# A change to a kernel

A Trainium2 kernel in raw Bass. Each change is traced through the code before it is run; then its result is given, and at the end why.

## The inputs

From the reference program:

~~~python
kernel_name = 'mk_conv_seq_d2_conv_nchw96_r2_7472c2'
~~~

The reference program's inputs, by name, type and shape:

~~~text
x: float32 [8, 48, 96, 96]
L0_conv_w_f: float32 [192, 96, 3, 3]
L0_conv_b_f: float32 [192]
L0_conv_w_b: float32 [192, 96, 3, 3]
L0_conv_b_b: float32 [192]
L0_conv_w_proj: float32 [48, 96]
L0_conv_gamma: float32 [48]
L0_conv_beta: float32 [48]
L1_conv_w_pw1: float32 [288, 48]
L1_conv_bn1_g: float32 [288]
L1_conv_bn1_b: float32 [288]
L1_conv_bn1_m: float32 [288]
L1_conv_bn1_v: float32 [288]
L1_conv_w_dw: float32 [288, 1, 3, 3]
L1_conv_bnd_g: float32 [288]
L1_conv_bnd_b: float32 [288]
L1_conv_bnd_m: float32 [288]
L1_conv_bnd_v: float32 [288]
L1_conv_w_pw2: float32 [48, 288]
L1_conv_bn2_g: float32 [48]
L1_conv_bn2_b: float32 [48]
L1_conv_bn2_m: float32 [48]
L1_conv_bn2_v: float32 [48]
L1_conv_w_mask: float32 [1, 48]
L1_conv_b_mask: float32 [1]
L1_conv_w_sal: float32 [288, 48]
L1_conv_b_sal: float32 [288]
~~~

## The kernel

This version passes the check below. Parts that the changes do not touch are left out, as marked.

~~~python
from contextlib import ExitStack
import numpy as np
import concourse.bass as bass
from concourse import mybir
F32 = mybir.dt.float32
F32R = mybir.dt.float32r
I32 = mybir.dt.int32
BF16 = mybir.dt.bfloat16
ACT = mybir.ActivationFunctionType
ALU = mybir.AluOpType
AX = mybir.AxisListType
B, C, H, W = 8, 48, 96, 96
HB = B // 2
HC = 48
HID = 288
P = 128
LO, HI = 0, 64
# ... lines 18 to 20 left out
HG = 96
NG = HID // HG
TOPK = 144
EPS = 1e-5
S1, T1, TAP, SD, TD, W2, NPAR = 0, 1, 2, 11, 12, 13, 64
UNITS = 3
UC = 64
# ... lines 28 to 32 left out
KEPT = 3
KEPT_PX = 2 * B * W
CONSTS = 3 * P + HG + 2 * UNITS * UC
ROW_B = B
P_IMAGES = (0, 4, 1, 5, 2, 6)
D_UNITS = (ROW_B, 3, 7)
D_IMAGES = D_UNITS[1:]
GROUPS = (0, 1, 3, 2)
W_A = 0
W_B = W_A + HB * P
W_DG = W_B + HB * 32
W_P2 = W_DG + len(P_IMAGES) * 9 * 32
FOLDED = 2 + 64
W_D2 = W_P2 + len(P_IMAGES) * 2 * FOLDED
W_B2 = W_D2 + len(D_IMAGES) * 64
W_PRM = W_B2 + 2 * P
W_PRB = W_PRM + 13 * (B + 1)
W_ZT = W_PRB + 4
WCOLS = W_ZT + 1
H1_PX = (CH + 2) * WP
SHARED = max(2 * KEPT * KEPT_PX, WCOLS + 5 * H1_PX + CPX)
def carved(shared, at, *shape):
# ... lines 55 to 57 left out
    flat = shared[:, at:at + size]
# ... lines 59 to 63 left out
def at_least(eng, sem, value):
    if not isinstance(value, int) or value > 0:
        eng.wait_ge(sem, value)
def recurrence(nc, x_steps, w_gates, w_kinds, h_rows, x_lanes, x_parts, x_copied, h_kept, w_proj, wp, wp_loaded):
    STEPS = H
    SETS = 8
    FULL = B * WP
    XC = 16
    XR = C - XC
    KEEP = 40.0
    with ExitStack() as ctx:
        def sb(name, shape, dt=F32):
            return ctx.enter_context(nc.sbuf_tensor(name, shape, dt))
        def sem(name):
            return ctx.enter_context(nc.semaphore(name))
# ... lines 79 to 84 left out
        state = [sb(f"state{e}", [P, 2, B, WP], F32R) for e in range(2)]
        x_both = [sb(f"x_both{e}", [P, B, WP], F32R) for e in range(2)]
        x_taps = [sb(f"x_taps{e}", [P, B, WP], F32R) for e in range(2)]
        x_last = [sb(f"x_last{e}", [P, B, WP], F32R) for e in range(2)]
        x_raw = [sb(f"x_raw{e}", [P, B, W]) for e in range(2)]
# ... lines 90 to 92 left out
        sig_o = [sb(f"sig_o{e}", [P, B, W]) for e in range(2)]
        h_new = [sb(f"h_new{e}", [P, B, W]) for e in range(2)]
# ... lines 95 to 141 left out
        def _(sp):
            def load_raw(t, e):
                for d in range(2):
                    a = x_steps[t, HI * d + XC:HI * d + C]
                    twice = bass.AP(tensor=a.tensor, offset=a.offset, ap=[[B * W, XR], [0, 2], [1, B * W]])
# ... lines 147 to 150 left out
            def shift(e):
                high = [x_both[e][HI * d:HI * d + HI:2].bitcast(F32).rearrange("p b w -> p (b w)") for d in range(2)]
                for d, a in enumerate(high):
                    own = x_taps[e][HI * d:HI * d + HI].bitcast(F32).rearrange("p b w -> p (b w)")[:, 0:FULL - 2]
                    two = bass.AP(tensor=a.tensor, offset=a.offset, ap=[a.ap[0], [1, 2], [1, FULL - 2]])
                    sp.dma_start(own, two).then_inc(taps_in[e], 16)
                for d, a in enumerate(high):
                    own = x_last[e][HI * d:HI * d + XR].bitcast(F32).rearrange("p b w -> p (b w)")
                    sp.dma_start(own, a).then_inc(last_in[e], 16)
            def store_h(i, e):
                for d in range(2):
                    two = i if d == 0 else i * -1 + (H // 2 - 1)
                    own = slice(HI * d, HI * d + HI)
                    row = e if d == 0 else 1 - e
                    if isinstance(two, int) and not KEPT <= two < H // 2 - KEPT:
                        to = h_kept[own, two if two < KEPT else two - H // 2 + 2 * KEPT, row]
                    else:
                        to = h_rows[two, own, row]
                    sp.dma_start(to, h_new[e][own]).then_inc(h_stored[e], 16)
# ... lines 170 to 214 left out
        def _(pe):
            pe.wait_ge(w_high_ready, 2)
            pe.wait_ge(ones_ready, 2)
            def product(p, d, m, w, n, moving, start=False, stop=False):
                own = slice(HI * d, HI * d + HI)
                return nc.tensor.matmul(gates[p][d][:, m, 0:NH], w[own, n, m, :], moving[own], start=start, stop=stop)
            def body(i, first, last):
                for e in range(2):
                    for p in range(2):
# ... lines 224 to 227 left out
                        at_least(pe, so_ready, q - 1)
# ... lines 229 to 260 left out
        def _(act):
# ... lines 262 to 264 left out
            nc.scalar.activation(w_part[:, 0, 0:1], state[0][:, 0, 0, 0:1].bitcast(F32), ACT.Copy)
            for d in range(2):
                act.wait_ge(w_loaded[d], 176)
            for part in (slice(4, 8), slice(0, 4)):
                nc.scalar.activation(w_high[:, part], w_raw[:, part], ACT.Copy).then_inc(w_high_ready, 1)
# ... lines 270 to 292 left out
        def _(dve):
# ... lines 294 to 302 left out
            def cast_x(u, e, loaded):
                dve.wait_ge(raw_in[e], loaded)
                nc.vector.tensor_copy(x_both[e][:, :, 1:1 + W], x_raw[e][:]).then_inc(x_cast, 1)
            def finish_x(u, e):
                dve.wait_ge(x_cast, u + 1)
                nc.vector.scalar_tensor_tensor(x_both[e][:, :, 1:1 + W], x_both[e][:, :, 1:1 + W].bitcast(F32), minus[:, 0:1],
                                               x_raw[e][:], ALU.mult, ALU.add).then_inc(x_ready, 1)
# ... lines 310 to 323 left out
            nc.vector.tensor_scalar(w_part[:], w_high[:, 7].bitcast(F32), kinds[:, 1:2], None, ALU.mult).then_inc(w_part_ready, 1)
            nc.vector.tensor_tensor(w_low[:, 4:7], w_raw[:, 4:7], w_high[:, 4:7].bitcast(F32), ALU.subtract).then_inc(w_low_ready, 1)
            dve.wait_ge(w_part_ready, 1)
            nc.vector.scalar_tensor_tensor(w_low[:, 7], w_raw[:, 7], kinds[:, 0:1], w_part[:], ALU.mult, ALU.add).then_inc(w_low_ready, 1)
# ... lines 328 to 333 left out
            def body(i, first, last):
                for e in range(2):
                    for p in range(2):
# ... lines 337 to 343 left out
                        nc.vector.tensor_tensor(f_c[p][:], sig_f[p][:], cell[p][:], ALU.mult).then_inc(fc_ready, 1)
# ... lines 345 to 347 left out
                        nc.vector.tensor_tensor(i_g[p][:], sig_i[p][:], tanh_g[p][:], ALU.mult).then_inc(ig_ready, 1)
                        dve.wait_ge(fc_ready, q + 1)
                        dve.wait_ge(ig_ready, q + 1)
                        nc.vector.tensor_tensor(cell[p][:], f_c[p][:], i_g[p][:], ALU.add).then_inc(cell_ready, 1)
                        dve.wait_ge(tc_ready, q + 1)
                        dve.wait_ge(so_ready, q + 1)
                        if p == 0:
                            if not (last and e == 1):
                                dve.wait_ge(next_in[e], 32 * (i + 1))
                            at_least(dve, h_stored[e], 32 * i)
                        nc.vector.tensor_tensor(h_new[e][:, halves(p)], sig_o[e][:, halves(p)], tanh_c[p][:],
                                                ALU.mult).then_inc(h_ready, 1)
# ... lines 360 to 364 left out
        def _(pool):
# ... lines 366 to 391 left out
            zeros = bass.AP(tensor=none.tensor, offset=none.offset, ap=[[0, 2], [1, 16 * B * W]])
# ... lines 393 to 400 left out
def projection(nc, h_rows, h_kept, wp, wp_loaded, y, stats):
    ROWS, BUFS = 2, 4
# ... lines 403 to 406 left out
    with ExitStack() as ctx:
        def sem(name):
            return ctx.enter_context(nc.semaphore(name))
        h_in = [ctx.enter_context(nc.sbuf_tensor(f"h_in{n}", [P, ROWS, B, W], F32)) for n in range(BUFS)]
# ... lines 411 to 414 left out
        def pair_at(i, n):
            if isinstance(i, int) and BUFS * i + n < HERE:
                place = BUFS * i + n
                return place if place < KEPT else place - HERE + H // 2
# ... lines 419 to 439 left out
        def _(pe):
            pe.wait_ge(wp_loaded, 16)
            def body(i):
                for k in range(TURN):
# ... lines 444 to 450 left out
                    at_least(pe, row_kept, TURN * (i - 1) + k + 1)
# ... lines 452 to 463 left out
                                         ps[:, k, 0:NH].rearrange("p (b r w) -> p b r w", b=HB, r=1),
                                         ACT.Identity).then_inc(row_kept, 1)
            turns(act, body)
        @block.vector
        def _(dve):
            def body(i):
                for k in range(TURN):
                    dve.wait_ge(row_kept, TURN * i + k + 1)
                    nc.vector.bn_stats(stats[:, bass.ds(row_at(i, k) * 6, 6)],
                                       y[:, :, bass.ds(row_at(i, k), 1), :]).then_inc(row_measured, 1)
# ... lines 474 to 480 stand in the diff
    BLOCK = 512
    BLOCKS = PX // BLOCK
    with ExitStack() as ctx:
        def sb(name, shape, dt=F32):
            return ctx.enter_context(nc.sbuf_tensor(name, shape, dt))
        def sem(name):
            return ctx.enter_context(nc.semaphore(name))
        pairing = sb("pairing", [P, P])
        nv = sb("nv", [P, 4, 8])
        half_stat = sb("half_stat", [P, 2])
# ... lines 491 to 496 left out
        x_in = [carved(shared, n * PART, PART) for n in range(BUFS)]
# ... lines 498 to 505 left out
        ident, ones = cst[:, P:2 * P], cst[:, 2 * P:3 * P]
        before = cst[:, 3 * P:3 * P + HG]
        sal = sb("sal", [HG, NG, B])
        spread = [sb(f"spread{n}", [HG, NG, HG]) for n in range(2)]
        above = sb("above", [HG, NG, B])
        chosen = sb("chosen", [HG, NG, B])
        scratch = sb("scratch", [HG, NG, HID])
        most = sb("most", [HG, 1])
        scales = sb("scales", [C, C])
        ps_s = ctx.enter_context(nc.psum_tensor("ps_s", [P, NG, B], F32))
        ps_b = [ctx.enter_context(nc.psum_tensor(f"ps_b{n}", [P, 512], F32)) for n in range(2)]
        ps_p = ctx.enter_context(nc.psum_tensor("ps_p", [P, NG, B], F32))
# ... lines 518 to 524 stand in the diff
        d, t = [0], [0]
        marks = {}
        def load(sp, i):
            sp.dma_start(x_in[i % BUFS][:], x_parts[i]).then_inc(x_loaded[i % BUFS], 16)
        def own(i):
            return y[:, i % HB].rearrange("p r w -> p (r w)")[:, i // HB * PART:(i // HB + 1) * PART]
        @block.sync
        def _(sp):
            sp.dma_start(pairing[:], consts[:, 0:P]).then_inc(pairing_loaded, 16)
            sp.dma_start(nv[:], norms).then_inc(nv_loaded, 16)
            sp.wait_ge(x_copied, 16 * 4 * PARTS)
# ... lines 536 to 549 left out
            for pair in range(HB):
                sp.dma_start(mask_rows[:, pair].rearrange("h (j x) -> j h x", x=BLOCK),
                             masks[32 * pair:32 * pair + BLOCKS]).then_inc(masks_stored, 16)
        @block.vector
        def _(dve):
# ... lines 555 to 561 left out
            then(nc.vector.scalar_tensor_tensor(moments[:, 1:2], half_stat[:, 0:1], half_stat[:, 0:1],
                                                half_stat[:, 1:2], ALU.mult, ALU.add))
# ... lines 564 to 568 left out
            nc.vector.tensor_scalar(ratio[:, 0:1], half_stat[:, 0:1], half_stat[:, 0:1], -1.0, ALU.mult,
                                    ALU.mult).then_inc(side_step, 1)
            dve.wait_ge(side_step, 2)
            then(nc.vector.tensor_tensor(nv[:, 0, 7:8], ratio[:, 0:1], half_stat[:, 1:2], ALU.add))
            then(nc.vector.tensor_scalar(tmp[:], nv[:, 0, :], EPS, None, ALU.add))
            dve.wait_ge(rooted, 1)
            then(nc.vector.reciprocal(ratio[:], root[:]))
            then(nc.vector.tensor_tensor(ratio[:], ratio[:], tmp[:], ALU.mult))
            then(nc.vector.tensor_tensor(ratio[:], ratio[:], root[:], ALU.add))
            then(nc.vector.tensor_scalar(root[:], ratio[:], 0.5, None, ALU.mult))
            then(nc.vector.reciprocal(ratio[:], root[:]))
            then(nc.vector.tensor_tensor(folded[:, 0, :], ratio[:], nv[:, 1, :], ALU.mult))
            nc.vector.tensor_tensor(tmp[:], folded[:, 0, :], nv[:, 3, :], ALU.mult).then_inc(side_step, 1)
            dve.wait_ge(side_step, 3)
            then(nc.vector.tensor_tensor(folded[:, 1, :], nv[:, 2, :], tmp[:], ALU.subtract))
            dve.wait_ge(mask_loaded, 48)
            nc.vector.tensor_scalar(limit[:, 1:2], limit[:, 0:1], -1.0, None, ALU.mult).then_inc(limit_ready, 1)
            for i in range(PARTS):
                dve.wait_ge(relued, i + 1)
                dve.wait_ge(x_loaded[i % BUFS], 16 * (i // BUFS) + 16)
                at = own(i)
                nc.vector.scalar_tensor_tensor(at, at, 1.0, x_in[i % BUFS][:], ALU.mult, ALU.add,
                                               accum_out=part_sums[:, i:i + 1]).then_inc(added, 1)
            dve.wait_ge(added, PARTS)
            nc.vector.tensor_reduce(sums[:], part_sums[:].rearrange("p (n b) -> p b n", b=HB), AX.X, ALU.add).then_inc(sums_ready, 1)
            def do(ins, wait=True):
                d[0] += 1
                ins.then_inc(dve_did, 1)
                if wait:
                    dve.wait_ge(dve_did, d[0])
            dve.wait_ge(loaded, 80)
            nc.vector.tensor_scalar(scales[:], ident[0:C, 0:C], folded[0:C, 0, 6:7], None, ALU.mult).then_inc(scales_ready, 1)
            for g in range(NG):
# ... lines 602 to 616 stand in the diff
                for g in range(NG):
                    do(nc.vector.tensor_scalar(scratch[:, g, :], ps_b[b % 2][0:HG, 0:HID], sal[:, g, b:b + 1], 0.0,
                                               ALU.is_gt, ALU.add, accum_out=above[:, g, b:b + 1]), False)
                marks["counted", b] = d[0]
            dve.wait_ge(dve_did, d[0])
            do(nc.vector.tensor_scalar(chosen[:], above[:], float(TOPK), None, ALU.is_lt))
            marks["chosen"] = d[0]
# ... lines 624 to 629 stand in the diff
            do(nc.vector.tensor_reduce(most[:], ps_t[0:HG], AX.X, ALU.max))
            dve.wait_ge(scales_spread, 1)
            for g in range(NG):
                nc.vector.tensor_tensor(par[:, g, W2:W2 + C], par[:, g, W2:W2 + C], ps_z[0:HG], ALU.mult).then_inc(w2_scaled, 1)
            dve.wait_ge(w2_scaled, NG)
            do(nc.vector.tensor_scalar(passes[0:1, 0:1], most[0:1], float(TOPK), 1.0, ALU.is_gt, ALU.add))
        @block.scalar
        def _(act):
            act.wait_ge(step, 6)
            nc.scalar.activation(root[:], tmp[:], ACT.Sqrt).then_inc(rooted, 1)
            act.wait_ge(step, 13)
            for i in range(PARTS):
                at = own(i)
                nc.scalar.activation(at, at, ACT.Relu, bias=folded[:, 1, 7:8],
                                     scale=folded[:, 0, 7:8]).then_inc(relued, 1)
            act.wait_ge(pe_did, 1)
# ... lines 646 to 651 stand in the diff
            pe.wait_ge(step, 3)
            nc.tensor.matmul(ps, pairing[:], moments[:], start=True, stop=True).then_inc(averaged, 1)
            pe.wait_ge(mask_loaded, 48)
            def block_of(j, pairs):
                for pair in pairs:
                    for half in range(2):
                        lanes = slice(64 * half, 64 * half + 64)
                        mm = nc.tensor.matmul(logits[32 * pair:32 * pair + 32, half, :], w_one[lanes, 31 - j:63 - j],
                                              y[lanes, pair].rearrange("p r w -> p (r w)")[:, BLOCK * j:BLOCK * (j + 1)],
                                              start=(j == 0), stop=(j == BLOCKS - 1), skip_group_check=True)
# ... lines 662 to 670 left out
            def did(mm, name):
                mm.then_inc(pe_did, 1)
                t[0] += 1
                assert t[0] == marks_pe(*name), name
            pe.wait_ge(loaded, 80)
            pe.wait_ge(sums_ready, 1)
            for g in range(NG):
                for half in range(2):
                    mm = nc.tensor.matmul(ps_s[0:HG, g, HB * half:HB * half + HB], ws[:, half, g, :], sums[:],
                                          start=(g == 0 and half == 0), stop=(g == NG - 1 and half == 1),
                                          skip_group_check=True)
            did(mm, ("sal", 0))
# ... lines 683 to 689 stand in the diff
                    ("spread", b))
                if b < 3:
                    block_of(BLOCKS - 3 + b, (2, 3))
            pe.wait_ge(dve_did, marks["chosen"])
            first = True
            for g in range(NG):
                for k in range(g + 1):
                    nc.tensor.matmul(ps_p[0:HG, g, :], (before if k == g else ones)[0:HG, 0:HG], chosen[:, k, :],
                                     start=first, stop=(g == NG - 1 and k == g), skip_group_check=True)
                    first = False
            for g in range(NG):
                mm = nc.tensor.matmul(ps_t[0:HG, :], ones[0:HG, 0:HG], chosen[:, g, :], start=(g == 0), stop=(g == NG - 1))
            did(mm, ("places", 0))
        @block.gpsimd
        def _(pool):
            nc.gpsimd.memset(w_one[:], 0.0).then_inc(one_clear, 1)
def marks_pe(what, n):
    if what == "sal":
        return 1
    if what == "spread":
# ... lines 710 to 716 stand in the diff
        def sb(name, shape, dt=F32):
# ... lines 718 to 729 stand in the diff
        ps_tail = ctx.enter_context(nc.psum_tensor("ps_tail", [P, 512], F32))
# ... lines 731 to 738 stand in the diff
            return bass.AP(tensor=ap.tensor, offset=ap.offset, ap=[ap.ap[0], [0, count]] + list(ap.ap[1:]))
        @block.sync
        def _(sp):
            n = sp.value_load(passes[0:1, 0:1], min_val=1, max_val=2)
            with sp.If(n > 1):
                sp.wait_ge(cleared, 2)
# ... lines 745 to 750 stand in the diff
        def _(pool):
            def program(q):
                nc.gpsimd.memset(tile(q)[:, W_B:W_B + HB * 32], 0.0)
                nc.gpsimd.memset(tile(q)[:, W_P2:W_PRM], 0.0).then_inc(cleared, 1)
            program(0)
            n = pool.value_load(passes[0:1, 0:1], min_val=1, max_val=2)
            with pool.If(n > 1):
                program(1)
        @block.tensor
        def _(pe):
            def program(q):
                for k, b in enumerate(ORDER):
                    pair, half = b % HB, b // HB
                    if half == 0:
                        pe.wait_ge(onehot_ready, (B + 1) * q + k + 2)
                        at_least(pe, w1_copied, HB * q + pair - 1)
                        for g in range(NG):
                            for h in range(2):
                                mm = nc.tensor.matmul(ps_w[pair % 2][64 * h:64 * h + 64, 0:TOPK], w1[:, g, :],
# ... lines 770 to 783 stand in the diff
                                                  par[:, g, :], start=(g == 0), stop=(g == NG - 1), skip_group_check=True)
                    mm.then_inc(gathered, 1)
                at_least(pe, last_copied, q)
                pe.wait_ge(onehot_ready, (B + 1) * (q + 1))
                for turn in range(2):
                    for g in range(NG):
                        for i in range(HB):
                            lane = 32 * ((i + 2 * turn) % HB)
                            mm = nc.tensor.matmul(ps_tail[lane:lane + 32, NPAR * turn:NPAR * (turn + 1)],
                                                  onehot_b[:, g, i, :, :], par[:, g, :],
                                                  start=(g == 0), stop=(g == NG - 1), skip_group_check=True)
                mm.then_inc(tail_gathered, 1)
            n = pe.value_load(passes[0:1, 0:1], min_val=1, max_val=2)
            program(0)
            with pe.If(n > 1):
                program(1)
        @block.scalar
        def _(act):
            def program(q):
                act.wait_ge(cleared, q + 1)
                for pair in range(HB):
                    act.wait_ge(w1_gathered, HB * q + pair + 1)
                    got = ps_w[pair % 2]
                    nc.scalar.activation(tile(q)[:, W_A + P * pair:W_A + P * (pair + 1)], got[:, 0:P], ACT.Copy)
                    for half in range(2):
# ... lines 809 to 830 stand in the diff
                    one.then_inc(onehot_ready, 1)
                dve.wait_ge(onehot_ready, (B + 1) * q + B)
                for g in range(NG):
                    one = nc.vector.tensor_copy(onehot_b[:, g].rearrange("p i h k -> p h i k"),
                                                onehot[:, g, :, P:TOPK].rearrange("p (h i) k -> p h i k", h=2))
                one.then_inc(onehot_ready, 1)
                dve.wait_ge(cleared, q + 1)
                for k, b in enumerate(ORDER):
                    dve.wait_ge(gathered, B * q + k + 1)
                    got = ps_q[k % 2]
# ... lines 841 to 855 stand in the diff
                        taps = bass.AP(tensor=col.tensor, offset=col.offset, ap=list(col.ap) + [[0, 32]])
                        to = W_DG + 32 * 9 * u
                        nc.vector.tensor_tensor(w[:, to:to + 32 * 9].rearrange("p (t k) -> p t k", t=9),
                                                repeated(ident32[:], 9), taps, ALU.mult).then_inc(diagonal, 1)
                    else:
                        u = D_IMAGES.index(b)
                        nc.vector.tensor_copy(w[:, W_D2 + 64 * u:W_D2 + 64 * u + C], got[:, W2:W2 + C]).then_inc(copied_out, 1)
                dve.wait_ge(tail_gathered, q + 1)
                nc.vector.tensor_copy(w[:, W_PRM + 13 * B:W_PRM + 13 * B + 13], ps_tail[:, 0:W2])
                for turn in range(2):
                    for half in range(2):
                        to = W_B2 + P * turn + 64 * half
                        nc.vector.tensor_scalar(w[:, to:to + C], ps_tail[:, NPAR * turn + W2:NPAR * turn + W2 + C],
                                                half_of[:, half:half + 1], None, ALU.mult)
                for x in range(2):
                    for h in range(2):
                        own = slice(64 * h, 64 * h + 64)
                        turn = x ^ h
                        nc.vector.tensor_copy(w[own, W_PRB + 2 * x:W_PRB + 2 * x + 2],
                                              ps_tail[own, NPAR * turn + SD:NPAR * turn + TD + 1])
                if q == 0:
                    nc.vector.tensor_copy(w[:, W_ZT:W_ZT + 1], folded[:, 1, 6:7]).then_inc(last_copied, 1)
                else:
                    nc.vector.memset(w[:, W_ZT:W_ZT + 1], 0.0).then_inc(last_copied, 1)
            program(0)
            n = dve.value_load(passes[0:1, 0:1], min_val=1, max_val=2)
            with dve.If(n > 1):
                program(1)
def bottleneck(nc, shared, y, out_lanes, packs, passes, mask_rows, masks_stored):
    NP, ND, NZ = len(P_IMAGES) // 2, len(D_UNITS), len(GROUPS)
    JOBS = 9
    with ExitStack() as ctx:
        def sb(name, shape, dt=F32):
            return ctx.enter_context(nc.sbuf_tensor(name, shape, dt))
        def sem(name):
            return ctx.enter_context(nc.semaphore(name))
        mask = sb("mask", [P, CPX], BF16)
        wt = carved(shared, 0, WCOLS)
        h1 = [carved(shared, WCOLS + H1_PX * n, CH + 2, WP) for n in range(5)] + [sb("h1_5", [P, CH + 2, WP])]
        h1p, h1d = h1[0:4], h1[4:6]
        acc = [sb(f"acc{n}", [P, CPX]) for n in range(ND)]
        h2p = [carved(shared, WCOLS + 5 * H1_PX, 2, NH)] + [sb(f"h2p{n}", [P, 2, NH]) for n in (1, 2)]
# ... lines 898 to 913 left out
        def par(unit, col):
# ... lines 915 to 940 left out
        def pair_of(b, c):
            return NP * c + P_IMAGES.index(b) // 2
        def h1_of(b, c):
            if b in P_IMAGES:
                return h1p[P_IMAGES.index(b) % 2 + 2 * (pair_of(b, c) % 2)]
            return h1d[(ND * c + D_UNITS.index(b)) % 2]
        def over_passes(eng, one_pass):
            one_pass(0)
            n = eng.value_load(passes[0:1, 0:1], min_val=1, max_val=2)
# ... lines 950 to 953 left out
        def _(sp):
# ... lines 955 to 972 left out
            npass = sp.value_load(passes[0:1, 0:1], min_val=1, max_val=2)
            with sp.If(npass > 1):
                sp.wait_ge(out_added, 16 * (ALL_Z - 1))
                sp.wait_ge(late_added, 16)
                sp.dma_start(wt[:], packs).then_inc(w_in, 16)
# ... lines 978 to 980 left out
        def _(pe):
            def one_pass(o):
                J, D, PU, Z = ALL_JOBS * o, ALL_D * o, ALL_P * o, ALL_Z * o
                def begin(j, bank):
                    if j not in (1, 2):
                        at_least(pe, relu1_done, 2 * (J + j) + bank)
                def pw1(c, pair, r):
                    j = job(c, pair, r)
                    lo, hi, _ = span(c, r)
                    for half in range(2):
                        own = slice(64 * half, 64 * half + 64)
                        begin(j, half)
                        mm = nc.tensor.matmul(bank_of(j, half)[:, 0:(hi - lo) * W], wt[own, W_A + P * pair:W_A + P * (pair + 1)],
                                              y[own, pair, lo:hi, :], start=True, stop=True)
                    mm.then_inc(pw1_done, 1)
                def pw1_b(c):
                    for r in range(2):
                        lo, hi, _ = span(c, r)
                        begin(job_b(c), r)
                        for pair in range(HB):
                            mm = nc.tensor.matmul(bank_of(job_b(c), r)[32 * pair:32 * pair + 32, 0:(hi - lo) * W],
                                                  wt[:, W_B + 32 * pair:W_B + 32 * (pair + 1)],
                                                  y[:, pair, lo:hi, :], start=True, stop=True)
                    mm.then_inc(pw1_done, 1)
                def taps(c, k, these):
# ... lines 1006 to 1009 left out
                    for tap in these:
                        dy, dx = divmod(tap, 3)
                        for m in range(2):
                            for x in range(2):
                                to = W_DG + 32 * (9 * (2 * k + x) + tap)
                                for i in range(2):
                                    for b in range(2):
                                        own = slice(64 * i + 32 * b, 64 * i + 32 * b + 32)
                                        lane = 64 * m + 32 * (b ^ x)
                                        mm = nc.tensor.matmul(psd[lane:lane + 32, 2 * x + i, 0:NH], wt[own, to:to + 32],
                                                              h1p[2 * (s % 2) + x][own, dy + 4 * m:dy + 4 * m + 4, dx:dx + W],
                                                              start=(tap == 0), stop=(tap == 8), skip_group_check=True)
                    if these[-1] == 8:
                        mm.then_inc(taps_done, 1)
                def pw2(c, g):
                    n, pair = group(c, g), GROUPS[g]
# ... lines 1026 to 1030 left out
                    if pair < NP:
                        s = NP * c + pair
                        pe.wait_ge(relu2p_done, 2 * (PU + s) + 3)
                        for i in range(2):
                            for half in range(2):
                                for m in range(2):
                                    own = slice(64 * m, 64 * m + 64)
                                    to = W_P2 + FOLDED * (2 * (2 * pair + half) + i) + 2
                                    mm = nc.tensor.matmul(to_sums[64 * half:64 * half + 64, m, 0:NH], wt[own, to:to + 64],
                                                          h2p[(2 * s + half) % 3][own, i, :], start=(i == 0), stop=False,
                                                          skip_group_check=True)
                        mm.then_inc(h2p_read, 1)
                    else:
                        pe.wait_ge(relu2_done, D + ND * c + D_UNITS.index(pair + HB) + 2)
                        for m in range(2):
                            for half in range(2):
                                d = D_UNITS.index(pair + HB * half)
                                to = W_D2 + 64 * D_IMAGES.index(pair + HB * half)
                                nc.tensor.matmul(to_sums[64 * half:64 * half + 64, m, 0:NH], wt[:, to:to + 64],
                                                 acc[d][:, m * NH:(m + 1) * NH], start=True, stop=False,
                                                 skip_group_check=True)
                    if pair < NP:
                        pe.wait_ge(relu2_done, D + ND * c + 2)
                    for m in range(2):
                        lane = 32 * ((pair + 2 * m) % HB)
                        mm = nc.tensor.matmul(to_sums[:, m, 0:NH], wt[lane:lane + 32, W_B2 + P * m:W_B2 + P * (m + 1)],
                                              h2b[lane:lane + 32, m, :], start=False, stop=True, skip_group_check=True)
# ... lines 1058 to 1101 left out
        def _(act):
# ... lines 1103 to 1107 left out
            def one_pass(o):
                J, D, PU, Z = ALL_JOBS * o, ALL_D * o, ALL_P * o, ALL_Z * o
                none = bass.AP(tensor=zero[:].tensor, offset=zero[:].offset, ap=[zero[:].ap[0], [0, W]])
                def clear_edge(h1, c, r):
                    if c == 0 and r == 0:
                        nc.scalar.activation(h1[:, 0, 1:1 + W], none, ACT.Copy)
                    if c == NCH - 1 and r == 1:
                        nc.scalar.activation(h1[:, CH + 1, 1:1 + W], none, ACT.Copy)
                def free(b, c):
                    if b in P_IMAGES:
# ... lines 1118 to 1122 left out
                def keep(b, c, r, bank):
# ... lines 1124 to 1126 left out
                    return nc.scalar.activation(h1[:, first:first + hi - lo, 1:1 + W],
                                                bank[:, 0:(hi - lo) * W].rearrange("p (r w) -> p r w", w=W), ACT.Relu,
                                                bias=par(b, T1), scale=par(b, S1))
                def relu1(c, pair, r):
                    j = job(c, pair, r)
                    act.wait_ge(pw1_done, J + j + 2)
                    for half in range(2):
                        b = pair + HB * half
# ... lines 1135 to 1142 left out
                def product(c, s, j):
# ... lines 1144 to 1149 left out
                    nc.scalar.activation(rows(acc[s][:]), window(h1d[d % 2], 0), ACT.Copy,
                                         scale=par(D_UNITS[s], TAP)).then_inc(prod_done, 1)
                def relu2(c, s):
# ... lines 1153 to 1155 left out
                    if s:
                        b = D_UNITS[s]
                        nc.scalar.activation(a[:], a[:], ACT.Relu, bias=par(b, TD), scale=par(b, SD)).then_inc(relu2_done, 1)
# ... lines 1159 to 1161 left out
                    nc.scalar.activation(h2b[:, 0, :], a[:, 0:NH], ACT.Relu, bias=par(ROW_B, TD), scale=par(ROW_B, SD))
                    for x in range(2):
                        own, to = slice(64 * x, 64 * x + 64), slice(64 * (1 - x), 64 * (1 - x) + 64)
                        col = W_PRB + 2 * x
                        last = nc.scalar.activation(h2b[to, 1, :], a[own, NH:2 * NH], ACT.Relu, bias=wt[own, col + 1:col + 2],
                                                    scale=wt[own, col:col + 1])
                    last.then_inc(relu2_done, 1)
                def relu2p(c, k, x):
# ... lines 1170 to 1172 left out
                    at_least(act, h2p_read, PU + s - 1 + x)
                    for i in range(2):
                        col = W_P2 + FOLDED * (2 * (2 * k + x) + i)
                        last = nc.scalar.activation(h2p[(2 * s + x) % 3][:, i, :], psd[:, 2 * x + i, 0:NH], ACT.Relu,
                                                    bias=wt[:, col + 1:col + 2], scale=wt[:, col:col + 1])
# ... lines 1178 to 1216 left out
        def _(dve):
            dve.sem_inc(acc_done, 1)
            dve.sem_inc(zm_done, 1)
            def one_pass(o):
                D, Z = ALL_D * o, ALL_Z * o
                TAPS = 8
                def add_taps(c, s, these):
# ... lines 1224 to 1226 left out
                    for tap in these:
# ... lines 1228 to 1230 left out
                        nc.vector.scalar_tensor_tensor(a, window(h1d[d % 2], tap), par(D_UNITS[s], TAP + tap), a, ALU.mult,
                                                       ALU.add).then_inc(acc_done if tap == TAPS else chain, 1)
                def masked(c, g):
# ... lines 1234 to 1236 left out
                    if n != LATE:
                        at_least(dve, out_added, 16 * ((ALL_Z - 1) * o + n - (n == LAST)))
                    zm, m = (v[:].rearrange("p (m n) -> p m n", m=2) for v in (z_late if n == LATE else z, mask))
                    nc.vector.scalar_tensor_tensor(zm, sums_of(n)[:, :, 0:NH], wt[:, W_ZT:W_ZT + 1], m, ALU.add,
                                                   ALU.mult).then_inc(zm_done, 1)
# ... lines 1242 to 1261 left out
        def _(pool):
            pool.wait_ge(masks_stored, 16 * HB)
# ... lines 1264 to 1267 left out
            def one_pass(o):
                Z = ALL_Z * o
                for n in range(ALL_Z):
# ... lines 1271 to 1276 left out
                    pool.dma_start(out_lanes[:, at:at + CPX], (z_late if late else z)[0:HI + C],
                                   accum_op=ALU.add).then_inc(late_added if late else out_added, 16)
# ... lines 1279 to 1281 left out
def build(nc, x_steps, x_lanes, w_gates, w_kinds, w_proj, norms, consts, w_sal, b_sal, hid, w_pw1, w_mask, b_mask, out):
    h_rows = nc.dram_tensor("h_rows", [H // 2, P, 2, B, W], F32).ap()
    packs = nc.dram_tensor("packs", [P, WCOLS], F32).ap()
    mask_rows = nc.dram_tensor("mask_rows", [2, HB, PX], BF16).ap()
    x_parts = nc.dram_tensor("x_parts", [X_PARTS, P, X1_PART], F32).ap()
    with ExitStack() as ctx:
        def sb(name, shape, dt=F32):
            return ctx.enter_context(nc.sbuf_tensor(name, shape, dt))
        x_copied, wp_loaded = (ctx.enter_context(nc.semaphore(name)) for name in ("x_copied", "wp_loaded"))
        shared = sb("shared", [P, SHARED])
        wp = sb("wp", [P, 64])
        h_kept = carved(shared, 0, 2 * KEPT, 2, B, W)
        recurrence(nc, x_steps, w_gates, w_kinds, h_rows, x_lanes, x_parts, x_copied, h_kept, w_proj, wp, wp_loaded)
        sums = sb("sums", [P, HB])
        folded = sb("folded", [P, 2, 8])
        passes = sb("passes", [1, 1], I32)
        packs_stored = ctx.enter_context(nc.semaphore("packs_stored"))
        masks_stored = ctx.enter_context(nc.semaphore("masks_stored"))
        y = sb("y", [P, HB, H, W])
        with ExitStack() as own:
            stats = own.enter_context(nc.sbuf_tensor("stats", [P, 6 * H], F32))
            projection(nc, h_rows, h_kept, wp, wp_loaded, y, stats)
            cst = own.enter_context(nc.sbuf_tensor("cst", [P, CONSTS], F32))
# ... lines 1305 to 1310 stand in the diff
            def prefetch(sp):
# ... lines 1312 to 1319 stand in the diff
           L1_conv_bnd_g, L1_conv_bnd_b, L1_conv_bnd_m, L1_conv_bnd_v, L1_conv_w_pw2,
           L1_conv_bn2_g, L1_conv_bn2_b, L1_conv_bn2_m, L1_conv_bn2_v, L1_conv_w_mask, L1_conv_b_mask,
           L1_conv_w_sal, L1_conv_b_sal):
    import concourse.bacc as bacc
    from concourse.bass_utils import run_bass_kernel_spmd
    def arr(a):
        return np.ascontiguousarray(a)
    def halves(a):
        out = np.zeros((P,) + a.shape[1:], np.float32)
        out[LO:LO + C] = a
# ... lines 1330 to 1360 left out
    for kind, (one, mid, two) in enumerate(((L1_conv_bn1_v, L1_conv_bnd_v, L1_conv_bn2_v),
# ... lines 1362 to 1364 left out
        norms[0:HG, kind, 0:NG] = arr(one).reshape(NG, HG).T
# ... lines 1366 to 1371 left out
    for half in range(2):
        for other in range(2):
            consts[64 * half + np.arange(C), 64 * other + np.arange(C)] = 0.5
# ... lines 1375 to 1377 left out
    place = np.full((units, UC), -2.0, np.float32)
    place[:, :C] = np.arange(units * C).reshape(units, C)
    consts[:, 3 * P + HG:] = place.reshape(-1)
# ... lines 1381 to 1385 left out
    hid = np.zeros((HG, NG, NPAR), np.float32)
# ... lines 1387 to 1396 left out
    x_steps = np.zeros((H, HI + C, B, W), np.float32)
# ... lines 1398 to 1410 left out
    got = r.results[0]["out"].reshape(HI + C, HB, H, W)
    return np.concatenate([got[first:first + C].transpose(1, 0, 2, 3) for first in (LO, HI)])
~~~

## The check

Each version is built for the chip and then run in the instruction-level simulator with its race detector on. The run must end, and the outputs must be finite and agree with the reference within bounds. A version can fail by a data race, a semaphore race, a deadlock, NaN or inf, wrong values, a read of memory that it has not written, or a refusal by the build. The simulator fills memory that was never written with NaN and refuses most reads of bytes that still belong to an earlier tile.

## Change 1, to the kernel above

~~~diff
--- before.py
+++ after.py
@@ -474,7 +474,7 @@
             turns(dve, body)
             dve.wait_ge(row_measured, H)
 def residual(nc, shared, y, stats, consts, norms, x_parts, x_copied, sums, folded, prefetch, w_mask, b_mask, mask_rows, masks_stored,
-             cst, ws, bs, par, loaded, place, passes):
+             cst, ws, bs, par, loaded, place, passes, ident32, half_of):
     PART = X1_PART
     PARTS = X_PARTS
     BUFS = 6
@@ -518,7 +518,7 @@
         ps_z = ctx.enter_context(nc.psum_tensor("ps_z", [P, C], F32))
         ps_t = ctx.enter_context(nc.psum_tensor("ps_t", [P, B], F32))
         ps = ps_t[:, 0:2]
-        sums_ready = sem("sums_ready")
+        sums_ready, spread_ready = sem("sums_ready"), sem("spread_ready")
         scales_ready, scales_spread, w2_scaled = (sem(n) for n in ("scales_ready", "scales_spread", "w2_scaled"))
         dve_did, pe_did, act_did = (sem(n) for n in ("dve_did", "pe_did", "act_did"))
         block = ctx.enter_context(nc.Block())
@@ -602,15 +602,7 @@
                 do(nc.vector.tensor_copy(par[:, g, S1:T1 + 1], folded[0:HG, :, g]), False)
                 do(nc.vector.tensor_copy(par[:, g, SD:TD + 1], folded[0:HG, :, NG + g]), False)
             dve.wait_ge(act_did, NG)
-            def spread_out(b):
-                for g in range(NG):
-                    do(nc.vector.tensor_scalar(spread[b % 2][:, g, :], ident[0:HG, 0:HG], sal[:, g, b:b + 1], None,
-                                               ALU.mult), False)
-                marks["spread", b] = d[0]
-            spread_out(0)
             for b in range(B):
-                if b + 1 < B:
-                    spread_out(b + 1)
                 dve.wait_ge(pe_did, marks_pe("spread", b))
                 if b:
                     dve.wait_ge(dve_did, marks["counted", b - 1])
@@ -624,6 +616,8 @@
             dve.wait_ge(limit_ready, 1)
             dve.wait_ge(logits_done, 1)
             nc.vector.tensor_scalar(masks, logits[:], limit[:, 1:2], None, ALU.is_ge).then_inc(masks_ready, 1)
+            nc.vector.tensor_reduce(ident32[:], ident.rearrange("p (k c) -> p c k", k=4), AX.X, ALU.add)
+            nc.vector.tensor_reduce(half_of[:], ident.rearrange("p (i h k) -> p h i k", i=HB, h=2), AX.XY, ALU.add)
             dve.wait_ge(pe_did, marks_pe("places", 0))
             do(nc.vector.scalar_tensor_tensor(place[:], ps_p[0:HG], 1.0, chosen[:], ALU.add, ALU.mult))
             do(nc.vector.tensor_scalar(place[:], place[:], -1.0, None, ALU.add))
@@ -646,6 +640,13 @@
             for g in range(NG):
                 nc.scalar.activation(sal[:, g, :], ps_s[0:HG, g, :], ACT.Sigmoid, bias=bs[:, g:g + 1],
                                      scale=1.0 / PX).then_inc(act_did, 1)
+            act.wait_ge(act_did, NG)
+            for b in range(B):
+                if b >= 2:
+                    act.wait_ge(pe_did, marks_pe("spread", b - 2))
+                for g in range(NG):
+                    one = nc.scalar.activation(spread[b % 2][:, g, :], ident[0:HG, 0:HG], ACT.Copy, scale=sal[:, g, b:b + 1])
+                one.then_inc(spread_ready, 1)
         @block.tensor
         def _(pe):
             pe.wait_ge(pairing_loaded, 16)
@@ -683,7 +684,7 @@
             pe.wait_ge(scales_ready, 1)
             nc.tensor.matmul(ps_z[0:HG, :], ones[0:C, 0:HG], scales[:], start=True, stop=True).then_inc(scales_spread, 1)
             for b in range(B):
-                pe.wait_ge(dve_did, marks["spread", b])
+                pe.wait_ge(spread_ready, b + 1)
                 if b >= 2:
                     pe.wait_ge(dve_did, marks["counted", b - 2])
                 did(nc.tensor.matmul(ps_b[b % 2][0:HG, 0:HID], ones[0:HG, 0:HG], spread[b % 2][:], start=True, stop=True),
@@ -710,7 +711,7 @@
         return 2 + n
     if what == "places":
         return 2 + B
-def gather(nc, shared, cst, par, w1, place, folded, packs, packs_stored, passes):
+def gather(nc, shared, cst, par, w1, place, folded, packs, packs_stored, passes, ident32, half_of):
     ORDER = [pair + HB * half for pair in range(HB) for half in range(2)]
     FOLD = C + 2
     with ExitStack() as ctx:
@@ -718,12 +719,9 @@
             return ctx.enter_context(nc.sbuf_tensor(name, shape, dt))
         def sem(name):
             return ctx.enter_context(nc.semaphore(name))
-        ident = cst[:, P:2 * P]
         ranks = sb("ranks", [HG, TOPK])
         onehot = sb("onehot", [HG, NG, B, TOPK])
         onehot_b = sb("onehot_b", [HG, NG, HB, 2, 16])
-        ident32 = sb("ident32", [P, 32])
-        half_of = sb("half_of", [P, 2])
         wt, spare = (carved(shared, n * WCOLS, WCOLS) for n in range(2))
         ps_w = [ctx.enter_context(nc.psum_tensor(f"ps_w{n}", [P, 512], F32)) for n in range(2)]
         ps_q = [ctx.enter_context(nc.psum_tensor(f"ps_q{n}", [P, 512], F32)) for n in range(2)]
@@ -731,8 +729,11 @@
         cleared, ranked, onehot_ready, w1_gathered, gathered, tail_gathered, w1_copied, copied_out, params_ready = (
             sem(n) for n in ("cleared", "ranked", "onehot_ready", "w1_gathered", "gathered", "tail_gathered", "w1_copied",
                              "copied_out", "params_ready"))
-        diagonal, last_copied = sem("diagonal"), sem("last_copied")
+        diagonal, last_copied, folds_copied = sem("diagonal"), sem("last_copied"), sem("folds_copied")
         block = ctx.enter_context(nc.Block())
+        ODD = len(P_IMAGES) // 2
+        def odd_before(n):
+            return min(max(n, 0) // 2, ODD)
         def tile(q):
             return spare if q else wt
         def repeated(ap, count):
@@ -745,6 +746,7 @@
                 sp.wait_ge(w1_copied, 2 * HB)
                 sp.wait_ge(diagonal, 2 * len(P_IMAGES))
                 sp.wait_ge(last_copied, 2)
+                sp.wait_ge(folds_copied, 2 * ODD)
                 sp.dma_start(packs, spare[:]).then_inc(packs_stored, 16)
                 sp.wait_ge(packs_stored, 16)
         @block.gpsimd
@@ -770,14 +772,9 @@
                                                       onehot[:, g, pair + HB * h, :], start=(g == 0), stop=(g == NG - 1),
                                                       skip_group_check=True)
                         mm.then_inc(w1_gathered, 1)
-                    at_least(pe, copied_out, B * q + k - 1)
-                    if b in P_IMAGES:
-                        for i in range(2):
-                            for g in range(NG):
-                                for m in range(2):
-                                    nc.tensor.matmul(ps_q[k % 2][64 * m:64 * m + 64, NPAR * (i + 1):NPAR * (i + 1) + FOLD],
-                                                     onehot[:, g, b, 64 * i:64 * i + 64], par[:, g, SD:SD + FOLD],
-                                                     start=(g == 0), stop=(g == NG - 1), skip_group_check=True)
+                    at_least(pe, params_ready, B * q + k - 1)
+                    at_least(pe, copied_out, (B - ODD) * q + max(k - 1, 0) - odd_before(k - 1))
+                    at_least(pe, folds_copied, ODD * q + odd_before(k - 1))
                     for g in range(NG):
                         for m in range(2):
                             mm = nc.tensor.matmul(ps_q[k % 2][64 * m:64 * m + 64, 0:NPAR], onehot[:, g, b, 64 * m:64 * m + 64],
@@ -809,22 +806,29 @@
                         own, to = slice(64 * half, 64 * half + 64), W_B + 32 * pair + 16 * half
                         last = nc.scalar.activation(tile(q)[own, to:to + 16], got[own, P:TOPK], ACT.Copy)
                     last.then_inc(w1_copied, 1)
+                    if pair < ODD:
+                        k = 2 * pair + 1
+                        act.wait_ge(params_ready, B * q + k + 1)
+                        to = W_P2 + 2 * FOLDED * k
+                        for i in range(2):
+                            for lane in range(0, P, 32):
+                                other = 64 * i + (lane % 64 ^ 32)
+                                one = nc.scalar.activation(tile(q)[lane:lane + 32, to + FOLDED * i:to + FOLDED * i + FOLD],
+                                                           ps_q[k % 2][other:other + 32, SD:SD + FOLD], ACT.Copy)
+                        one.then_inc(folds_copied, 1)
             n = act.value_load(passes[0:1, 0:1], min_val=1, max_val=2)
             program(0)
             with act.If(n > 1):
                 program(1)
         @block.vector
         def _(dve):
-            nc.vector.tensor_reduce(ident32[:], ident.rearrange("p (k c) -> p c k", k=4), AX.X, ALU.add).then_inc(ranked, 1)
-            nc.vector.tensor_reduce(half_of[:], ident.rearrange("p (i h k) -> p h i k", i=HB, h=2), AX.XY,
-                                    ALU.add).then_inc(ranked, 1)
             def program(q):
                 w = tile(q)
                 at = 3 * P + HG + q * UNITS * UC
                 units = cst[0:HG, at:at + UNITS * UC].rearrange("p (u k) -> p u k", u=UNITS)[:, :, 0:C]
                 at_least(dve, tail_gathered, q)
                 nc.vector.tensor_copy(ranks[:].rearrange("p (u k) -> p u k", u=UNITS), units).then_inc(ranked, 1)
-                dve.wait_ge(ranked, q + 3)
+                dve.wait_ge(ranked, q + 1)
                 for b in ORDER:
                     for g in range(NG):
                         one = nc.vector.tensor_scalar(onehot[:, g, b, :], ranks[:], place[:, g, b:b + 1], None, ALU.is_equal)
@@ -841,15 +845,13 @@
                     nc.vector.tensor_copy(w[:, W_PRM + 13 * b:W_PRM + 13 * b + 13], got[:, 0:W2]).then_inc(params_ready, 1)
                     if b in P_IMAGES:
                         u = P_IMAGES.index(b)
-                        folds = got[:, NPAR:3 * NPAR].rearrange("p (i c) -> p i c", i=2)[:, :, 0:FOLD]
                         to = W_P2 + 2 * FOLDED * u
-                        fold_to = w[:, to:to + 2 * FOLDED].rearrange("p (i c) -> p i c", i=2)[:, :, 0:FOLD]
                         if u % 2 == 0:
-                            nc.vector.tensor_copy(fold_to, folds).then_inc(copied_out, 1)
-                        else:
-                            for lane in range(0, P, 32):
-                                other = lane ^ 32
-                                one = nc.vector.tensor_copy(fold_to[lane:lane + 32], folds[other:other + 32])
+                            for i in range(2):
+                                for m in range(2):
+                                    one = nc.vector.tensor_copy(
+                                        w[64 * m:64 * m + 64, to + FOLDED * i:to + FOLDED * i + FOLD],
+                                        got[64 * i:64 * i + 64, SD:SD + FOLD])
                             one.then_inc(copied_out, 1)
                         dve.wait_ge(params_ready, B * q + k + 1)
                         col = w[:, W_PRM + 13 * b + TAP:W_PRM + 13 * b + TAP + 9]
@@ -1305,6 +1307,8 @@
             par = own.enter_context(nc.sbuf_tensor("par", [HG, NG, NPAR], F32))
             w1 = own.enter_context(nc.sbuf_tensor("w1", [HG, NG, 64], F32))
             place = own.enter_context(nc.sbuf_tensor("place", [HG, NG, B], F32))
+            ident32 = own.enter_context(nc.sbuf_tensor("ident32", [P, 32], F32))
+            half_of = own.enter_context(nc.sbuf_tensor("half_of", [P, 2], F32))
             ws = own.enter_context(nc.sbuf_tensor("ws", [P, 2, NG, HG], F32))
             bs = own.enter_context(nc.sbuf_tensor("bs", [HG, NG], F32))
             loaded = own.enter_context(nc.semaphore("selection_loaded"))
@@ -1312,8 +1316,8 @@
                 for to, src in ((cst, consts), (ws, w_sal), (bs, b_sal), (par, hid), (w1, w_pw1)):
                     sp.dma_start(to[:], src).then_inc(loaded, 16)
             residual(nc, shared, y, stats, consts, norms, x_parts, x_copied, sums, folded, prefetch, w_mask, b_mask, mask_rows,
-                     masks_stored, cst, ws, bs, par, loaded, place, passes)
-            gather(nc, shared, cst, par, w1, place, folded, packs, packs_stored, passes)
+                     masks_stored, cst, ws, bs, par, loaded, place, passes, ident32, half_of)
+            gather(nc, shared, cst, par, w1, place, folded, packs, packs_stored, passes, ident32, half_of)
         bottleneck(nc, shared, y, out, packs, passes, mask_rows, masks_stored)
 def kernel(x, L0_conv_w_f, L0_conv_b_f, L0_conv_w_b, L0_conv_b_b, L0_conv_w_proj, L0_conv_gamma, L0_conv_beta,
            L1_conv_w_pw1, L1_conv_bn1_g, L1_conv_bn1_b, L1_conv_bn1_m, L1_conv_bn1_v, L1_conv_w_dw,
~~~

### Trace

1. Hunks in order.
   - `residual` takes `ident32` and `half_of`.
   - New semaphore `spread_ready`.
   - DVE loses `spread_out`, which wrote `spread[b % 2]` and `marks["spread", b]`.
   - DVE gains two `tensor_reduce`s into `ident32` and `half_of` after the masks.
   - ACT gains a loop writing `spread[b % 2]` from `ident` and `sal`.
   - PE waits on `spread_ready`.
   - `gather` loses `ident` and its own two tiles, and gains `folds_copied`, `ODD` and `odd_before`.
   - SP waits for `folds_copied`.
   - PE drops the fold matmuls into `ps_q` columns 64 and up, and splits its reuse wait in three.
   - ACT copies folds for odd images; DVE does so only for even ones.
   - `ranked` goes from `q + 3` to `q + 1`.
   - `build` allocates the two tiles in the `own` stack.

2. Are the ACT inputs in `residual` ready? `ident` is in `cst`. ACT waits `pe_did` 1; that matmul follows `pe.wait_ge(loaded, 80)`, so the load is complete. `sal` is written by three Sigmoids, each incrementing `act_did`, and `act.wait_ge(act_did, NG)` precedes the first use as a pointer scale. That closes the stale-scalar question.

3. `spread` slots. b=0 and b=1 are first writes. At b=2, `marks_pe("spread", 0)` = 2, and `pe_did` reaches 2 when matmul 0 (after `sal`=1) completes. At b=7 the wait is 2+5=7, so matmul 5 is complete. PE waits `spread_ready >= b + 1`, incremented on the last of three ACT instructions. ScalarE's queue is strict FIFO, so the earlier two are covered. `ps_b[b % 2]` still waits `marks["counted", b - 2]`, and that dictionary is filled by the DVE body, traced earlier. No printed line still uses `marks["spread", ...]`.

4. What else went with `dve_did, marks["spread", b]`? It also told PE that the `par` copies were done, but PE reads `par` only in `gather`. `ps_b` has no earlier reader for b=0,1. `block_of` reads `y`, and `sums_ready` is waited before. DVE keeps `act_did, NG` for its own reads of `sal`, and `pe_did` 2+b for `ps_b`. `scratch` reuse keeps the wait on `counted, b - 1`.

5. Exactness: `is_gt` compares `ps_b` with `sal`, so a rounding difference would change ranks. The Trainium skill, in "ScalarE: Activation LUTs", gives the affine as one fused multiply-add with a single rounding; 1·sal+0 and 0·sal+0 are exact. Copy with a pointer scale is already used in `product`, so the form is legal.

6. `ident32` and `half_of`: DVE waited `loaded, 80` before. The shapes are [P,32] from `p (k c) -> p c k` and [P,2] from XY, as before. Neither carries an increment. Later DVE instructions do, and DVE waits for them with `do(place...)`; the queue is in order, and the reader in `gather` is the same engine much later. `ranked` now has one increment per pass, so `q + 1` gives 1 and 2. `ident` has no remaining use in the printed `gather`.

7. Space. In `gather` the 136 bytes only move. In `residual` they are new. `y` is 147456; `shared` holds at least WCOLS=3666 floats plus the h1 areas, about 37 KB; `cst` 3456, `spread` 2304, `scratch` 3456 and the smaller tiles bring it near 204 KB (decimal). `onehot` (13824) exists only in `gather`, which is the larger phase, so growth in `residual` does not set the peak.

8. Fold values. The main group puts unit r of image b on partition r, columns 0..63; SD+FOLD = 61 fits. The old fold copy for half i was units 64i..64i+63 on both lane halves. New even: `w[64m..]` takes `got[64i:64i+64, SD:SD+FOLD]`, the same. Old odd: lane block L took unit 64i+((L^32)%64). New: `64 * i + (lane % 64 ^ 32)`, and `%` binds before `^`: L=0→32, 32→0, 64→32, 96→0, plus 64i. Equal. ORDER is 0,4,1,5,2,6,3,7, so u=k for k<6, and ACT's k=2·pair+1 gives 1,3,5 with `to = W_P2 + 2 * FOLDED * k`. Every start partition is 0/32/64/96 with 32 rows, or 0/64 with 64.

9. Counts. `copied_out` rises at k=0,2,4,6,7: 5 per pass, B−ODD=5. `folds_copied` rises 3, `params_ready` 8. PE at k needs images 0..k−2 finished.
   - k=2: n=1, params 1, copied 1, folds 0.
   - k=3: params 2, copied 1, folds 1, so image 1 has left `ps_q[1]`.
   - k=5: copied 2, folds 2.
   - k=7: n=6, copied 3, folds 3 (image 5 gone).
   - q=1, k=0: params 7, copied 5, folds 3, covering image 6. k=1: params 8, copied 5.

   Each semaphore has one incrementing engine, so no count is met by foreign increments.

10. Can ACT and DVE meet in `ps_q[1]`? PSUM collisions count reads against reads. For odd k below 6, DVE's parameter copy reads the bank, and ACT waits `params_ready >= B*q + k + 1`, after that copy. DVE's remaining work for that image multiplies `col` from `w` by `ident32`, all SBUF. DVE returns to `ps_q[1]` at k+2 after `gathered`, which PE issues only after `folds_copied`. For k=7, the wait of 3 does it. Even images use the other bank and DVE alone.

11. Deadlock? ACT at pair 0 waits params 2, needing PE k=0,1, which need no fold. PE k=3 then needs folds 1. PE k=4 needs `w1_copied` 1, already given before the fold wait. ACT pair 1 waits `w1_gathered` 2 (PE k=2) and params 4 (k=3); PE k=5 needs folds 2. ACT pair 2 waits params 6 (k=5), before PE k=7 needs folds 3. PE k=6 needs `w1_copied` 2. No cycle.

12. Destination in `wt`/`spare`: the Pool memset of `W_P2:W_PRM` ends in `cleared`, and ACT waits `cleared, q + 1` at the top. ACT fold columns belong to odd u, DVE's to even u. SP waits `folds_copied, 6`; the DVE copies are covered by `last_copied`, issued last on its in-order queue. No SP wait on `copied_out` exists that could be left unreachable.

13. Weighing: no fault is found. The riskiest new access is ACT reading `ps_q[1]` between DVE's parameter copy and PE's next write, closed by `act.wait_ge(params_ready, B * q + k + 1)` and `at_least(pe, folds_copied, ODD * q + odd_before(k - 1))`. The forecast is a pass.

Verdict before the run: it passes the check (chance of passing: 92 in 100).

### Result

The version passed the check. It also gave the right result on a Trainium2 chip.

## Why change 1 passed

A near version failed with a data race:

~~~text
PsumBankConflict: PSUM bank conflict (core 0): DVE READ(ps_q1) and the earlier Activation READ(ps_q1) both use PSUM bank 3, partitions 0-31, and nothing orders them: the earlier instruction is Activation instruction #1897 and engine DVE is only synchronized with Activation instructions through #1890.
Prior Instruction I-3226 : ACT Activation out=[dt.float32@shared_set+898564:[[9334, 32], [1, 50]]] in=[dt.float32@ps_q1_set+11:[[512, 32], [1, 50]], 0, 1, 0] func=ActivationFunctionType.Copy 
Current Instruction I-3350 : DVE TensorCopy wait:S[gathered]>=2 out=[dt.float32@shared_set+3596:[[9334, 128], [1, 13]]] in=[dt.float32@ps_q1_set:[[512, 128], [1, 13]]]  update:S[params_ready]++1
~~~

From that version to this one:

~~~diff
--- before.py
+++ after.py
@@ -809,5 +809,5 @@
                     if pair < ODD:
                         k = 2 * pair + 1
-                        act.wait_ge(gathered, B * q + k + 1)
+                        act.wait_ge(params_ready, B * q + k + 1)
                         to = W_P2 + 2 * FOLDED * k
                         for i in range(2):
~~~

The place most likely to break is PSUM bank `ps_q1`, which now has two readers. DVE copies an image's parameters with `got[:, 0:W2]`, and ACT copies its folds from `ps_q[k % 2][other:other + 32, SD:SD + FOLD]`. The PSUM page decides the case: two engines on one bank and 32-partition quadrant at once collide, even read against read.

`act.wait_ge(params_ready, B * q + k + 1)` makes ACT start only after DVE's parameter read of that image is complete. For odd k below 6, DVE's remaining work on the image, the `repeated(ident32[:], 9)` product, reads only SBUF. DVE reads the bank again only after `gathered` for k+2, and PE issues that group only after `at_least(pe, folds_copied, ODD * q + odd_before(k - 1))`.

The near version waited for `gathered` at the same value. That is the signal on which DVE starts too (`wait:S[gathered]>=2`), so nothing ordered the two reads. The message fits k = 1. DVE writes column 3596 = 3544 + 13·4, the parameters of image 4. ACT reads `ps_q1_set+11`, which is column SD on partitions 0-31, and writes 898564 = 96·9334 + 2500, which is lane 96 at W_P2 + 132.

Write reuse is held by the split counts: 5 `copied_out` and 3 `folds_copied` per pass.

The trace in hindsight. Step 10 decided it: it counted reads against reads and named the `params_ready` wait that the near version lacks. Step 9's counts recompute correctly, for example params 7, copied 5, folds 3 at q=1, k=0. Step 8's lane map 32, 0, 32, 0 and step 11's chain also hold. Step 7 rested partly on left-out allocations in `residual`, with its 204 KB an estimate; the successful build settles that the version fits. Step 5's legality remark leaned on `par` in `bottleneck`, whose body is left out; the build and the right result on the chip settle that the scaled Copy is accepted and good enough for the check.

To carry over. When a PSUM evacuation is split between ScalarE and VectorE, check that one engine's access to the bank and quadrant waits for the other's completion, even if both only read different columns; a shared wait on the matmul orders neither against the other.
